# A change to a kernel

A Trainium2 kernel in raw Bass. Each change is traced through the code before it is run; then its result is given, and at the end why.

## The inputs

The reference program's inputs, by name, type and shape:

~~~text
L0_attn_x: float32 [4, 1024, 256]
L0_attn_W_Q: float32 [512, 256]
L0_attn_W_K: float32 [512, 256]
L0_attn_W_V: float32 [512, 256]
L0_attn_W_g_w: float32 [512, 256]
L0_attn_W_g_b: float32 [512]
L0_attn_W_O: float32 [256, 512]
L0_attn_decay_log: float32 [8]
L0_ffn_gate_w: float32 [8, 256]
L0_ffn_gate_up_proj: float32 [8, 2048, 256]
L0_ffn_down_proj: float32 [8, 256, 1024]
L1_attn_Wq: float32 [256, 256]
L1_attn_bq: float32 [256]
L1_attn_Wk: float32 [256, 256]
L1_attn_bk: float32 [256]
L1_attn_Wv: float32 [256, 256]
L1_attn_bv: float32 [256]
L1_ffn_w_gate: float32 [704, 256]
L1_ffn_w_up: float32 [704, 256]
L1_ffn_w_down: float32 [256, 704]
~~~

## The kernel

This version passes the check below. Parts that the changes do not touch are left out, as marked.

~~~python
from contextlib import ExitStack
import concourse.bass as bass
from concourse import mybir
F32 = mybir.dt.float32
F32R = mybir.dt.float32r
U32 = mybir.dt.uint32
I32 = mybir.dt.int32
ALU = mybir.AluOpType
ACT = mybir.ActivationFunctionType
AX = mybir.AxisListType
P = 128
B, SEQ, DM = 4, 1024, 256
NT = B * SEQ // P
NC = SEQ // P
KD = DM // P
NH, DK = 8, 64
HD = NH * DK
NM = HD // P
HV = DK + 1
NE, FI = 8, 1024
BLK = 512
NBLK = (2 * B * SEQ + NE * (BLK - 1)) // BLK
STR = B * SEQ + BLK
TOPK = 32
FF = 704
QB = 16
LN_EPS = 1e-5
DEN_EPS = 1e-6
GONE = -3.0e38
class Steps:
    def __init__(self, sem, per_round):
        self.sem, self.per_round, self.base, self.n = sem, per_round, 0, 0
    def begin(self, base):
        self.base, self.n = base, 0
    def one(self):
        self.n += 1
        return 1
    def value(self):
        return self.base + self.n
class Shared:
    def __init__(self, ins):
        self.x = ins["x"]
        self.xT = ins["xT"]
        self.decay_log = ins["decay_log"]
        self.gupT = ins["gupT"]
        self.downT = ins["downT"]
        self.Wq1T = ins["Wq1T"]
        self.Wk1T = ins["Wk1T"]
        self.Wv1T = ins["Wv1T"]
# ... lines 50 to 55 left out
def build_constants(nc, g):
    with ExitStack() as ctx:
        def sem(name):
            return ctx.enter_context(nc.semaphore(name))
        def sb(name, shape, dt=F32):
            return ctx.enter_context(nc.sbuf_tensor(name, shape, dt))
# ... lines 62 to 69 left out
        after = sb("after", [P, P])
        left = sb("left", [P, 1])
        with nc.Block() as block:
# ... lines 73 to 79 left out
            def _(pool):
# ... lines 81 to 86 left out
                nc.gpsimd.iota(left[:, :], [[0, 1]], base=P - 1, channel_multiplier=-1,
# ... lines 88 to 108 left out
            def _(dve):
# ... lines 110 to 125 left out
                nc.vector.tensor_scalar(lng[:, :], softp[:, :], -1.0, None, ALU.mult).then_inc(clamped, 1)
                nc.vector.tensor_scalar(lnf[0:DK, :], softp[0:DK, 0:NH:2], -1.0, None, ALU.mult)
                nc.vector.tensor_scalar(lnf[DK:P, :], softp[DK:P, 1:NH:2], -1.0, None,
                                        ALU.mult).then_inc(clamped, 1)
            @block.scalar
            def _(act):
                act.wait_ge(clamped, 1)
                nc.scalar.activation(softp[:, :], decay[:, :], ACT.Exp, scale=-1.0).then_inc(lng_ready, 1)
                act.wait_ge(lng_ready, 1)
                nc.scalar.activation(softp[:, :], softp[:, :], ACT.Ln, bias=1.0).then_inc(lng_ready, 1)
                act.wait_ge(clamped, 4)
                for h in range(NH):
                    last = nc.scalar.activation(g.decay_mask[:, h, :], rel[:, :], ACT.Exp,
                                                scale=lng[:, h:h + 1])
                last.then_inc(table, 1)
                for m in range(NM):
                    nc.scalar.activation(g.q_decay[:, m, :], after[:, :], ACT.Exp, scale=lnf[:, m:m + 1])
                nc.scalar.activation(g.k_decay[:, :], lng[:, :], ACT.Exp, scale=left[:, 0:1])
                nc.scalar.activation(g.chunk_decay[:, :], lnf[:, :], ACT.Exp,
                                     scale=float(P)).then_inc(table, 1)
                act.wait_ge(table, 2)
def stage_linear_attention(nc, g):
    with ExitStack() as ctx:
        def sem(name):
            return ctx.enter_context(nc.semaphore(name))
        def sb(name, shape, dt=F32):
            return ctx.enter_context(nc.sbuf_tensor(name, shape, dt))
# ... lines 153 to 167 left out
        add = sb("add", [P, 2, 4 * HV])
        pre = sb("pre", [P, B, DM])
        x1 = sb("x1", [P, B, DM])
        x1T = sb("x1T", [P, B, KD, P])
        stats = sb("stats", [P, B, 6])
        mv = sb("mv", [P, B, 2])
        vare = sb("vare", [P, B])
# ... lines 175 to 180 left out
        best = sb("best", [P, B, 8])
# ... lines 182 to 191 left out
        pause = sb("pause", [P, 1])
# ... lines 193 to 205 left out
        dve_step, y_done = sem("dve_step"), sem("y_done")
        var_ready, rstd_done, x1_done = sem("var_ready"), sem("rstd_done"), sem("x1_done")
# ... lines 208 to 227 left out
        with nc.Block() as block:
            @block.sync
            def _(sp):
                def one(c, first):
                    if not first:
                        sp.wait_ge(tanh_done, c * B)
                    sp.dma_start(xT[:, :, :], g.xT[c]).then_inc(xT_in, 16)
                    if not first:
                        sp.wait_ge(var_ready, c)
                    sp.dma_start(xin[:, :, :], g.x_rows[c]).then_inc(x_in, 16)
# ... lines 238 to 241 left out
            def _(pe):
# ... lines 243 to 302 left out
                def scores(c, b, first):
# ... lines 304 to 317 left out
                    for i in range(NM):
                        for odd in range(2):
                            rows = slice(DK * odd, DK * odd + DK)
# ... lines 321 to 362 left out
                def one(c, first, last):
                    if not last:
                        project(c, first)
                    if not first:
                        output(c)
                    if not last:
                        scores(c, 0, first)
                        scores(c, 1, first)
                        values(c, 0, first)
                    if not first:
                        turn_x1(c)
                    if not last:
                        scores(c, 2, first)
                        values(c, 1, first)
                    if not first:
                        logits(c)
                    if not last:
                        scores(c, 3, first)
                        values(c, 2, first)
                    if not first:
                        ranks(c)
                    if not last:
                        values(c, 3, first)
                rounds(pe, one)
            @block.scalar
            def _(act):
                def project(c, first):
                    for u in range(2 * NM):
# ... lines 391 to 393 left out
                        nc.scalar.activation(neg_relu[:, k, :], pj[k][:, :], ACT.Relu,
                                             scale=-1.0).then_inc(relu_done, 1)
# ... lines 396 to 398 left out
                        nc.scalar.activation(expu[:, k, :], neg_relu[:, k, :], ACT.Exp,
                                             scale=-1.0).then_inc(exp_done, 1)
                    for b in range(B):
# ... lines 402 to 409 left out
                        nc.scalar.activation(gate_t[:, b, :], gate_z[:, b, :], ACT.Tanh,
                                             scale=0.5).then_inc(tanh_done, 1)
                def output(c):
                    for b in range(B):
                        k = b % 2
                        act.wait_ge(tr_full[k], tr_use(c, b // 2) + 1)
                        nc.scalar.copy(yT[:, b, :], tr[k][:, :]).then_inc(tr_free[k], 1)
                def turn_x1(c):
# ... lines 418 to 421 left out
                    nc.scalar.copy(g.rows[:, bass.ds(c * B - B, B), :], x1[:, :, :]).then_inc(kept_done, 1)
# ... lines 423 to 425 left out
                def one(c, first, last):
                    if not last:
                        project(c, first)
                    if not first:
                        output(c)
                        turn_x1(c)
                        router(c)
                rounds(act, one)
            @block.vector
            def _(dve):
# ... lines 436 to 453 left out
                def add_residual(c):
# ... lines 455 to 464 left out
                    dve.wait_ge(dve_step, steps.value())
# ... lines 466 to 469 left out
                    dve.wait_ge(dve_step, steps.value())
                    nc.vector.tensor_scalar(vare[:, :], mv[:, :, 1], LN_EPS, None, ALU.add).then_inc(var_ready, 1)
                def normalise(c):
                    dve.wait_ge(rstd_done, c)
                    if not (isinstance(c, int) and c == 1):
                        dve.wait_ge(sent, c * 32 * B - 32 * B)
                        dve.wait_ge(kept_done, c - 1)
                        for k in range(2):
                            dve.wait_ge(tr_full[k], tr_use(c - 1, 3) + 1 if isinstance(c, int) else c * 5 - 4)
                    for b in range(B):
                        last = nc.vector.tensor_scalar(x1[:, b, :], pre[:, b, :], mv[:, b, 0:1],
                                                       rstd[:, b:b + 1], ALU.subtract, ALU.mult)
                    last.then_inc(x1_done, 1)
                def heads(c, b, first):
# ... lines 484 to 487 left out
                    nc.vector.tensor_tensor(k_dec[:, b, :].rearrange("p (h d) -> p h d", d=DK),
                                            tr[k][:, :].rearrange("p (h d) -> p h d", d=DK),
                                            g.k_decay[:, :].unsqueeze(2).to_broadcast([P, NH, DK]),
                                            ALU.mult).then_inc(tr_free[k], 1)
                    for odd in range(2):
# ... lines 493 to 495 left out
                        nc.vector.tensor_tensor(probs[:, b % 2, odd:NH:2, :],
                                                sc[odd][:, :].rearrange("p (h i) -> p h i", i=P),
                                                g.decay_mask[:, odd:NH:2, :],
                                                ALU.mult).then_inc(sc_free[odd], 1)
                def divide(c, b, first):
                    dve.wait_ge(tanh_done, c * B + b + 1)
                    for half in range(2):
# ... lines 503 to 505 left out
                        nc.vector.tensor_scalar(den[:, 0, hs], heads_of[:, :, DK], DEN_EPS, 2.0,
                                                ALU.add, ALU.mult).then_inc(dve_step, steps.one())
                        dve.wait_ge(dve_step, steps.value())
                        nc.vector.reciprocal(den[:, 1, hs], den[:, 0, hs]).then_inc(dve_step, steps.one())
                        dve.wait_ge(dve_step, steps.value())
                        if half == 0 and not first:
                            dve.wait_ge(tr_full[b % 2], tr_use(c, b // 2) + 1)
                        nc.vector.tensor_tensor(
                            y[:, b, :].rearrange("p (h d) -> p h d", d=DK)[:, hs, :], heads_of[:, :, 0:DK],
                            den[:, 1, hs].unsqueeze(2).to_broadcast([P, 4, DK]),
                            ALU.mult).then_inc(av_free, 1)
                    dve.wait_ge(av_free, c * 2 * B + 2 * b + 2)
                    nc.vector.scalar_tensor_tensor(out=y[:, b, :], in0=gate_t[:, b, :], scalar=1.0,
                                                   in1=y[:, b, :], op0=ALU.add,
                                                   op1=ALU.mult).then_inc(y_done, 1)
                    for half in range(2):
# ... lines 522 to 525 left out
                        nc.vector.tensor_tensor(add[:, half, :], st[:, 0:4 * HV], g.diag[:, :],
                                                ALU.mult).then_inc(st_free, 1)
# ... lines 528 to 626 left out
                nc.vector.memset(pause[:, :], 0.0).then_inc(begun, 1)
                rounds(dve, one)
            @block.gpsimd
            def _(pool):
                def decay_q(c, first):
                    for m in range(NM):
# ... lines 633 to 636 left out
                        nc.gpsimd.tensor_tensor(q_dec[:, m, :].rearrange("p (b i) -> p b i", i=P),
                                                qk[:, m, :].rearrange("p (b i) -> p b i", i=P),
                                                g.q_decay[:, m, :].unsqueeze(1).to_broadcast([P, B, P]),
                                                ALU.mult).then_inc(qdec_done, 1)
                def spread(c):
                    pool.wait_ge(var_ready, c)
                    nc.gpsimd.tensor_tensor(rstd[:, :], vare[:, :], g.neg_half[:, 0:B],
                                            ALU.pow).then_inc(rstd_done, 1)
                def carry(c, b):
# ... lines 646 to 648 left out
                    nc.gpsimd.tensor_tensor(state, state,
                                            g.chunk_decay[:, :].unsqueeze(2).to_broadcast([P, NM, 2 * HV]),
                                            ALU.mult).then_inc(state_step, 1)
                    pool.wait_ge(state_step, n + 1)
                    for half in range(2):
                        pool.wait_ge(st_free, c * 2 * B + 2 * b + half + 1)
                        part = g.state[:, b, 4 * HV * half:4 * HV * (half + 1)]
                        nc.gpsimd.tensor_tensor(part, part, add[:, half, :], ALU.add).then_inc(state_step, 1)
# ... lines 657 to 666 left out
                def one(c, first, last):
                    if not last:
                        decay_q(c, first)
                    if not first:
                        spread(c)
                    if not last:
                        for b in range(B - 1):
                            carry(c, b)
                    if not first:
                        send(c)
                    if not last:
                        carry(c, B - 1)
# ... lines 679 to 682 left out
        def sem(name):
            return ctx.enter_context(nc.semaphore(name))
        def sb(name, shape, dt=F32):
            return ctx.enter_context(nc.sbuf_tensor(name, shape, dt))
# ... lines 687 to 761 left out
def stage_experts(nc, g):
    with ExitStack() as ctx:
        def sem(name):
            return ctx.enter_context(nc.semaphore(name))
        def sb(name, shape, dt=F32):
            return ctx.enter_context(nc.sbuf_tensor(name, shape, dt))
# ... lines 768 to 787 left out
        turned, x_hi_done, x_lo_done = sem("turned"), sem("x_hi_done"), sem("x_lo_done")
# ... lines 789 to 796 left out
        with nc.Block() as block:
            @block.sync
            def _(sp):
                def load(i, first):
                    row = sp.value_load(g.blk_row[0:1, bass.ds(i, 1)], min_val=0, max_val=NE * STR)
                    sp.wait_ge(turned, i * 2)
# ... lines 803 to 818 left out
            def _(pe):
                def turn(i):
                    pe.wait_ge(xs_in, i * 16 + 16)
                    pe.wait_ge(x_lo_done, i * 2)
                    for d in range(KD):
# ... lines 824 to 826 left out
                        mm.then_inc(turned, 1)
# ... lines 828 to 857 left out
                def one(i, more):
                    up(i)
                    if more:
                        turn(i + 1)
                    down(i)
# ... lines 863 to 865 left out
            def _(act):
                def cut_up(i, m):
                    if m % (NMF // 2) == 0:
                        act.wait_ge(up_in[m // (NMF // 2)], i * 16 + 16)
                    nc.scalar.copy(up_hi[:, m, :], up_raw[:, m * PIECE:(m + 1) * PIECE]).then_inc(up_hi_done, 1)
# ... lines 871 to 874 left out
                def cut_x(i):
                    for d in range(KD):
                        act.wait_ge(turned, i * 2 + d + 1)
                        nc.scalar.copy(x_hi[:, d, :], turn_ps[d][:, :]).then_inc(x_hi_done, 1)
                def cut_h(i, m):
# ... lines 880 to 882 left out
                    nc.scalar.copy(h_hi[:, m, :], h[:, m % 2, :]).then_inc(h_hi_done, 1)
                def one(i, more):
                    for m in range(NMF + 1):
                        if m < NMF:
                            act.wait_ge(gate_full, i * NMF + m + 1)
                            act.wait_ge(gate_free, i * NMF + m + 1)
                            nc.scalar.activation(tanh[:, m % 2, :], gate_ps[m % 2][:, :], ACT.Tanh,
                                                 scale=0.5).then_inc(tanh_done, 1)
# ... lines 891 to 914 left out
            def _(dve):
# ... lines 916 to 924 left out
                def one(i, more):
                    for m in range(NMF + 1):
                        if m < NMF:
                            dve.wait_ge(tanh_done, i * NMF + m + 1)
                            nc.vector.scalar_tensor_tensor(out=silu[:, m % 2, :], in0=tanh[:, m % 2, :], scalar=1.0,
                                                           in1=gate_ps[m % 2][:, :], op0=ALU.add,
                                                           op1=ALU.mult).then_inc(gate_free, 1)
                            dve.wait_ge(up_full, i * NMF + m + 1)
                            dve.wait_ge(gate_free, i * NMF + m + 3)
                            nc.vector.scalar_tensor_tensor(out=h[:, m % 2, :], in0=silu[:, m % 2, :], scalar=0.5,
                                                           in1=up_ps[m % 2][:, :], op0=ALU.mult,
                                                           op1=ALU.mult).then_inc(up_free, 1)
                        if m:
                            rest_h(i, m - 1)
                    if more:
                        rest_x(i + 1)
# ... lines 941 to 958 left out
def stage_combine(nc, g):
    with ExitStack() as ctx:
        def sem(name):
            return ctx.enter_context(nc.semaphore(name))
        def sb(name, shape, dt=F32):
            return ctx.enter_context(nc.sbuf_tensor(name, shape, dt))
# ... lines 965 to 970 left out
        pre = sb("pre2", [P, B, DM])
        x2 = sb("x2", [P, B, DM])
        x2T = sb("x2T", [P, KD, B * P])
        stats, mv = sb("stats2", [P, B, 6]), sb("mv2", [P, B, 2])
        vare, rstd, pause = sb("vare2", [P, B]), sb("rstd2", [P, B]), sb("pause2", [P, 1])
# ... lines 976 to 979 left out
        combined, dve_step = sem("combined"), sem("dve_step2")
        var_ready, rstd_done, x2_done = sem("var_ready2"), sem("rstd_done2"), sem("x2_done")
        turned, turn_free, kept = sem("turned2"), sem("turn_free2"), sem("kept2")
# ... lines 983 to 989 left out
        with nc.Block() as block:
# ... lines 991 to 997 left out
            def _(pool):
                def one(c, s, j, first):
                    if not first:
                        pool.wait_ge(gathered[s], j * 128)
                    nc.gpsimd.tensor_copy(slot_u[:, s, :], g.slot_of[:, bass.ds(c * 2 * B, 2 * B)]
                                          ).then_inc(slots_ready, 1)
                    pool.wait_ge(slots_ready, c + 1)
                    if not first:
                        pool.wait_ge(combined, c - 1)
                    nc.gpsimd.tensor_tensor(pause_pool[:, :], g.neg_half[:, 0:1], g.neg_half[:, 1:2], ALU.add)
                    for a in range(2 * B):
                        nc.gpsimd.indirect_dma_start(
                            out=y[:, s, a, :], out_offset=None, in_=g.expert_out,
                            in_offset=bass.IndirectOffsetOnAxis(ap=slot_u[:, s, a:a + 1], axis=0)
                        ).then_inc(gathered[s], 16)
                    if not (first and s == 0):
                        spread(c)
                def spread(c):
                    pool.wait_ge(var_ready, c)
                    nc.gpsimd.tensor_tensor(rstd[:, :], vare[:, :], g.neg_half[:, 0:B],
                                            ALU.pow).then_inc(rstd_done, 1)
                rounds(pool, one)
                spread(NC)
            @block.vector
            def _(dve):
                steps = Steps(dve_step, 3)
                def one(c, s, j, first):
                    steps.begin(c * steps.per_round)
                    dve.wait_ge(gathered[s], j * 128 + 128)
                    for b in range(B):
                        last = nc.vector.scalar_tensor_tensor(
                            out=pre[:, b, :], in0=y[:, s, 2 * b, :], scalar=g.share[:, c * B + b, 0:1],
                            in1=g.rows[:, c * B + b, :], op0=ALU.mult, op1=ALU.add)
                    last.then_inc(dve_step, steps.one())
                    dve.wait_ge(dve_step, steps.value())
                    for b in range(B):
                        last = nc.vector.scalar_tensor_tensor(
                            out=pre[:, b, :], in0=y[:, s, 2 * b + 1, :], scalar=g.share[:, c * B + b, 1:2],
                            in1=pre[:, b, :], op0=ALU.mult, op1=ALU.add)
                    last.then_inc(combined, 1)
                    dve.wait_ge(combined, c + 1)
                    for b in range(B):
                        last = nc.vector.bn_stats(stats[:, b, :], pre[:, b, :])
                    last.then_inc(dve_step, steps.one())
                    dve.wait_ge(dve_step, steps.value())
                    nc.vector.memset(pause[:, :], 0.0)
                    for b in range(B):
                        last = nc.vector.bn_aggr(mv[:, b, :], stats[:, b, :])
                    last.then_inc(dve_step, steps.one())
                    dve.wait_ge(dve_step, steps.value())
                    nc.vector.tensor_scalar(vare[:, :], mv[:, :, 1], LN_EPS, None, ALU.add).then_inc(var_ready, 1)
                    assert steps.n == steps.per_round
                    dve.wait_ge(rstd_done, c + 1)
                    dve.wait_ge(turned, c * KD)
                    dve.wait_ge(kept, c)
                    for b in range(B):
                        last = nc.vector.tensor_scalar(x2[:, b, :], pre[:, b, :], mv[:, b, 0:1],
                                                       rstd[:, b:b + 1], ALU.subtract, ALU.mult)
                    last.then_inc(x2_done, 1)
                    for k in range(2):
                        dve.wait_ge(v_full, c * 2 + k + 1)
                        nc.vector.tensor_tensor(g.v[:, bass.ds(c * B + 2 * k, 2), :],
                                                v_ps[k][:, :].rearrange("p (b n) -> p b n", b=2),
                                                bv[:, :].unsqueeze(1).to_broadcast([P, 2, DM]),
# ... lines 1062 to 1064 left out
            def _(pe):
                def one(c, s, j, first):
                    pe.wait_ge(x2_done, c + 1)
                    pe.wait_ge(turn_free, c * KD)
                    for d in range(KD):
# ... lines 1070 to 1072 left out
                        mm.then_inc(turned, 1)
# ... lines 1074 to 1095 left out
            def _(act):
                def one(c, s, j, first):
                    for d in range(KD):
                        act.wait_ge(turned, c * KD + d + 1)
                        nc.scalar.copy(x2T[:, d, :], turn_ps[d][:, :]).then_inc(turn_free, 1)
                    nc.scalar.copy(g.rows[:, bass.ds(c * B, B), :], x2[:, :, :]).then_inc(kept, 1)
                    for n in range(2 * KD):
                        f = n % KD
                        act.wait_ge(qk_full, c * 2 * KD + n + 1)
                        src = qk_ps[n % 2][:, :].rearrange("p (b i) -> p b i", b=B)
                        if n < KD:
                            nc.scalar.activation(g.q[:, f, bass.ds(c * B, B), :], src, ACT.Identity,
                                                 bias=bq[:, f:f + 1]).then_inc(qk_free, 1)
                        else:
                            nc.scalar.activation(g.k[:, f, :, bass.ds(c * P, P)], src, ACT.Identity,
                                                 bias=bk[:, f:f + 1]).then_inc(qk_free, 1)
                act.wait_ge(weights_in, 96)
                rounds(act, one)
def stage_sparse_attention(nc, g):
    with ExitStack() as ctx:
        def sem(name):
            return ctx.enter_context(nc.semaphore(name))
# ... lines 1118 to 1124 stand in the diff
        total, share = sb("total", [P, 2]), sb("share1", [P, 2])
# ... lines 1126 to 1135 stand in the diff
        def tiles(eng, one):
            for b in range(B):
                one(b, b, True)
            with eng.Fori(1, NC) as c:
                for b in range(B):
                    one(c * B + b, b, False)
        with nc.Block() as block:
            @block.scalar
            def _(act):
                def query(t, b, first):
                    if not first or b >= 2:
                        act.wait_ge(scored, t - 1)
                    nc.scalar.copy(q_now[:, b % 2, :, :], g.q[:, :, t, :]).then_inc(q_ready, 1)
                def turn(t):
                    for k in range(2):
                        act.wait_ge(turned, t * 2 + k + 1)
                        if k == 0:
# ... lines 1153 to 1160 stand in the diff
                turn(NT - 1)
            @block.tensor
            def _(pe):
                def score(t, b, first):
# ... lines 1165 to 1171 stand in the diff
                                                  g.k[:, d, b, half * 512:(half + 1) * 512],
                                                  start=(d == 0), stop=(d == KD - 1))
                    mm.then_inc(scored, 1)
                def weigh(t, b, first):
                    s = b % 2
                    pe.wait_ge(selected, t + 1)
                    for k in range(2):
                        pe.wait_ge(turn_free, t * 2)
                        for i in range(4):
                            n = 4 * k + i
                            mm = nc.tensor.transpose(turn_ps[k][:, i * P:(i + 1) * P],
                                                     kept[:, s, n * P:(n + 1) * P], g.ident[:, :])
                        mm.then_inc(turned, 1)
                    pe.wait_ge(out_free, t)
                    for n in range(NC):
                        if n % 4 == 0:
                            pe.wait_ge(turn_free, t * 2 + n // 4 + 1)
                        mm = nc.tensor.matmul(out_ps[:, :], keptT[:, n, :], g.v[:, n * B + b, :],
                                              start=(n == 0), stop=(n == NC - 1))
                    mm.then_inc(out_full, 1)
                def one(t, b, first):
                    score(t, b, first)
                    if not (first and b == 0):
                        weigh(t - 1, (b - 1) % B, first)
                tiles(pe, one)
# ... lines 1197 to 1270 stand in the diff
    RG = 88
    NR = FF // RG
    NKF = (FF + P - 1) // P
    LASTK = FF - (NKF - 1) * P
    HALF = FF // 2
    with ExitStack() as ctx:
        def sem(name):
            return ctx.enter_context(nc.semaphore(name))
        def sb(name, shape, dt=F32):
            return ctx.enter_context(nc.sbuf_tensor(name, shape, dt))
        gateT, upT, downT = sb("gateT", [P, KD, FF]), sb("upT", [P, KD, FF]), sb("w_downT", [P, NKF, DM])
        raw = [sb("raw_gate", [RG, NR * DM]), sb("raw_up", [RG, NR * DM]), sb("raw_down", [P, KD * FF])]
        wa, wm = sb("wa", [P, NR * DM]), sb("wm", [P, NR * DM])
        wscale, wover = sb("wscale", [P, P]), sb("wover", [P, P])
        xa, xm, xq = sb("xa", [P, DM]), sb("xm", [P, DM]), sb("xq", [P, DM])
        xscale, xover = sb("xscale", [P, DM // QB]), sb("xover", [P, DM // QB])
        ha, hm, hq = sb("ha", [P, 2, FF]), sb("hm", [P, 2, FF]), sb("hq", [P, 2, FF])
# ... lines 1288 to 1290 left out
        pre, stats, mv = sb("pre4", [P, DM]), sb("stats4", [P, 6]), sb("mv4", [P, 2])
        vare, rstd, pause = sb("vare4", [P, 1]), sb("rstd4", [P, 1]), sb("pause4", [P, 1])
# ... lines 1293 to 1299 left out
        step, pool_step, ln_step = sem("step4"), sem("pool_step4"), sem("ln_step4")
# ... lines 1301 to 1304 left out
        y_full, y_added, var_ready, rstd_done = sem("y4_full"), sem("y_added"), sem("var_ready4"), sem("rstd_done4")
        finished, stored = sem("finished4"), sem("stored4")
# ... lines 1307 to 1310 left out
        def spread_out(scale, rows, n):
            return scale[0:rows, 0:n].unsqueeze(2).to_broadcast([rows, n, QB])
        def rounds(eng, one):
            for t in range(4):
                one(t, t % 2, lambda n: n <= t, True)
            with eng.Fori(2, NT // 2 - 1) as j:
                for s in range(2):
                    one(2 * j + s, s, lambda n: True, True)
            for t in range(NT - 2, NT):
                one(t, t % 2, lambda n: True, t < NT - 1)
        with nc.Block() as block:
            @block.sync
            def _(sp):
# ... lines 1324 to 1328 left out
                with sp.Fori(0, NC) as c:
                    sp.wait_ge(finished, c * B + B)
                    sp.dma_start(g.out_rows[c], g.rows[:, bass.ds(c * B, B), :]).then_inc(stored, 16)
                sp.wait_ge(stored, 16 * NC)
            @block.vector
            def _(dve):
                steps = Steps(step, 10)
                def scaled(src, a, m, scale, over, rows, cols, done):
                    n = cols // QB
                    nc.vector.tensor_reduce(scale[0:rows, 0:n], by_block(src), AX.X, ALU.max,
                                            apply_absolute_value=True).then_inc(step, steps.one())
                    dve.wait_ge(step, steps.value())
                    nc.vector.tensor_scalar(scale[0:rows, 0:n], scale[0:rows, 0:n], SIXTH, 1e-12,
                                            ALU.mult, ALU.max).then_inc(step, steps.one())
                    dve.wait_ge(step, steps.value())
                    nc.vector.reciprocal(over[0:rows, 0:n], scale[0:rows, 0:n]).then_inc(step, steps.one())
                    dve.wait_ge(step, steps.value())
                    a, m = a[0:rows, 0:cols], m[0:rows, 0:cols]
                    nc.vector.tensor_tensor(by_block(a), by_block(src), spread_out(over, rows, n),
                                            ALU.mult).then_inc(step, steps.one())
                    dve.wait_ge(step, steps.value())
                    nc.vector.tensor_scalar(m.bitcast(I32), a.bitcast(I32), 0x7F800000, None,
                                            ALU.bitwise_and).then_inc(step, steps.one())
                    dve.wait_ge(step, steps.value())
                    nc.vector.tensor_scalar(m, m, 1.0, MAGIC, ALU.max, ALU.mult).then_inc(done, 1)
                def scale_x(t):
                    dve.wait_ge(xq_done, t)
                    scaled(g.rows[:, t, :], xa, xm, xscale, xover, P, DM, x_scaled)
                def act_h(t, s):
                    dve.wait_ge(tanh_done, t + 1)
                    nc.vector.scalar_tensor_tensor(out=silu[:, :].rearrange("p (a n) -> p a n", a=2),
                                                   in0=tanh[:, :].rearrange("p (a n) -> p a n", a=2), scalar=1.0,
                                                   in1=halves(gate_ps), op0=ALU.add,
                                                   op1=ALU.mult).then_inc(silu_done, 1)
                    dve.wait_ge(up_full, t + 1)
                    dve.wait_ge(silu_done, t + 1)
                    nc.vector.scalar_tensor_tensor(out=h[:, :].rearrange("p (a n) -> p a n", a=2),
                                                   in0=silu[:, :].rearrange("p (a n) -> p a n", a=2), scalar=0.5,
                                                   in1=halves(up_ps), op0=ALU.mult,
                                                   op1=ALU.mult).then_inc(h_done, 1)
                    dve.wait_ge(h_done, t + 1)
                    if not (isinstance(t, int) and t < 2):
                        dve.wait_ge(hq_done, t - 1)
                    scaled(h[:, :], ha[:, s, :], hm[:, s, :], hscale[:, s, :], hover, P, FF, h_scaled)
                def finish(t):
                    dve.wait_ge(y_full, t + 1)
                    dve.wait_ge(finished, t)
                    nc.vector.tensor_tensor(pre[:, :], y_ps[:, :], g.rows[:, t, :], ALU.add).then_inc(y_added, 1)
                    dve.wait_ge(y_added, t + 1)
                    nc.vector.bn_stats(stats[:, :], pre[:, :]).then_inc(ln_step, 1)
                    dve.wait_ge(ln_step, t * 2 + 1)
                    nc.vector.memset(pause[:, :], 0.0)
                    nc.vector.bn_aggr(mv[:, :], stats[:, :]).then_inc(ln_step, 1)
                    dve.wait_ge(ln_step, t * 2 + 2)
                    nc.vector.tensor_scalar(vare[:, :], mv[:, 1:2], LN_EPS, None, ALU.add).then_inc(var_ready, 1)
                def normalise(t):
                    dve.wait_ge(rstd_done, t + 1)
                    nc.vector.tensor_scalar(g.rows[:, t, :], pre[:, :], mv[:, 0:1], rstd[:, 0:1],
                                            ALU.subtract, ALU.mult).then_inc(finished, 1)
                def one(t, s, back, more):
                    steps.begin(t * 10 + 20)
                    if back(3):
                        finish(t - 3)
                    if more:
                        scale_x(t + 1)
                    act_h(t, s)
                    if back(3):
                        normalise(t - 3)
                    assert steps.n == (10 if more else 5)
                steps.begin(0)
                for k in range(3):
# ... lines 1400 to 1402 left out
                    rows, cols = raw[k].shape
# ... lines 1404 to 1411 left out
            def _(pool):
                steps = Steps(pool_step, 4)
                def rounded(a, m, scale, out, rows, cols, done):
                    a, m = a[0:rows, 0:cols], m[0:rows, 0:cols]
                    nc.gpsimd.tensor_tensor(a, a, m, ALU.add).then_inc(pool_step, steps.one())
                    pool.wait_ge(pool_step, steps.value())
                    nc.gpsimd.tensor_tensor(a, a, m, ALU.subtract).then_inc(pool_step, steps.one())
                    pool.wait_ge(pool_step, steps.value())
                    nc.gpsimd.tensor_tensor(by_block(out), by_block(a), spread_out(scale, rows, cols // QB),
                                            ALU.mult).then_inc(done, 1)
# ... lines 1422 to 1425 left out
                def one(t, s, back, more):
                    steps.begin(t * 4 + 8)
                    if back(3):
                        spread(t - 3)
                    if more:
                        round_x(t + 1)
                    pool.wait_ge(h_scaled, t + 1)
                    if not (isinstance(t, int) and t < 2):
                        pool.wait_ge(h_turned, t - 1)
                    rounded(ha[:, s, :], hm[:, s, :], hscale[:, s, :], hq[:, s, :], P, FF, hq_done)
                def spread(t):
                    pool.wait_ge(var_ready, t + 1)
                    nc.gpsimd.tensor_tensor(rstd[:, :], vare[:, :], g.neg_half[:, 0:1],
                                            ALU.pow).then_inc(rstd_done, 1)
                steps.begin(0)
                for k in range(3):
                    pool.wait_ge(w_scaled, k + 1)
                    rows, cols = raw[k].shape
# ... lines 1444 to 1450 left out
            def _(pe):
                def turn_weights():
# ... lines 1453 to 1467 left out
                    for r in range(KD):
                        pe.wait_ge(w_kept, n)
                        for k in range(NKF):
                            rows = P if k < NKF - 1 else LASTK
# ... lines 1472 to 1492 left out
                def down(t, s):
                    pe.wait_ge(hq_done, t + 1)
                    pe.wait_ge(hT_done, t)
                    for k in range(NKF):
                        rows = P if k < NKF - 1 else LASTK
# ... lines 1498 to 1502 left out
                    for k in range(NKF):
                        rows = P if k < NKF - 1 else LASTK
# ... lines 1505 to 1507 left out
                def one(t, s, back, more):
                    gate_up(t)
                    if back(2):
                        down(t - 2, s)
# ... lines 1512 to 1516 left out
            def _(act):
# ... lines 1518 to 1522 left out
                def one(t, s, back, more):
                    act.wait_ge(x_turned, t + 1)
                    nc.scalar.copy(xqT[:, :, :], turnx_ps[:, 0:KD * P].rearrange("p (d i) -> p d i", i=P)
                                   ).then_inc(xT_done, 1)
                    act.wait_ge(gate_full, t + 1)
                    act.wait_ge(silu_done, t)
                    nc.scalar.activation(tanh[:, :].rearrange("p (a n) -> p a n", a=2), halves(gate_ps), ACT.Tanh,
                                         scale=0.5).then_inc(tanh_done, 1)
                    if back(2):
                        act.wait_ge(h_turned, t - 1)
                        keep(hT_done)
# ... lines 1534 to 1553 left out
        def sb(name, shape, dt=F32):
            return ctx.enter_context(nc.sbuf_tensor(name, shape, dt))
# ... lines 1556 to 1561 left out
        g.rows = sb("rows", [P, NT, DM])
        g.share = sb("share", [P, NT, 2])
# ... lines 1564 to 1606 left out
def lay_out(inputs):
    import numpy as np
    def cut(w):
        rows, cols = w.shape
# ... lines 1611 to 1641 left out
~~~

## The check

Each version is built for the chip and then run in the instruction-level simulator with its race detector on. The run must end, and the outputs must be finite and agree with the reference within bounds. A version can fail by a data race, a semaphore race, a deadlock, NaN or inf, wrong values, a read of memory that it has not written, or a refusal by the build. The simulator fills memory that was never written with NaN and refuses most reads of bytes that still belong to an earlier tile.

## Change 1, to the kernel above

~~~diff
--- before.py
+++ after.py
@@ -1118,7 +1118,8 @@
         def sb(name, shape, dt=F32):
             return ctx.enter_context(nc.sbuf_tensor(name, shape, dt))
         q_now = sb("q_now", [P, 2, KD, P])
-        left = sb("scores_left", [P, SEQ])
+        left = sb("scores_left", [P, 2, SEQ])
+        scores = sb("scores", [P, 2, SEQ])
         kept = sb("kept", [P, 2, SEQ])
         keptT = sb("keptT", [P, NC, P])
         best = sb("best32", [P, 2, TOPK])
@@ -1126,10 +1127,12 @@
         pre = sb("pre3", [P, DM])
         stats, mv = sb("stats3", [P, 6]), sb("mv3", [P, 2])
         vare, rstd, pause = sb("vare3", [P, 1]), sb("rstd3", [P, 1]), sb("pause3", [P, 1])
+        pause_ln, gone = sb("pause_ln", [P, 1]), sb("gone", [P, 1])
         score_ps = [ctx.enter_context(nc.psum_tensor(f"score_ps{k}", [P, SEQ], F32)) for k in range(2)]
         turn_ps = [ctx.enter_context(nc.psum_tensor(f"turn3_ps{k}", [P, 512], F32)) for k in range(2)]
         out_ps = ctx.enter_context(nc.psum_tensor("out_ps", [P, DM], F32))
-        q_ready, scored, selected = sem("q_ready"), sem("scored"), sem("selected")
+        q_ready, scored, scores_in = sem("q_ready"), sem("scored"), sem("scores_in")
+        taken, gone_set, marked, selected = sem("taken"), sem("gone_set"), sem("marked"), sem("selected")
         turned, turn_free, out_full, out_free = sem("turned3"), sem("turn_free3"), sem("out_full"), sem("out_free")
         ln_step = sem("ln_step")
         dve_step, var_ready, rstd_done, finished = sem("dve_step3"), sem("var_ready3"), sem("rstd_done3"), sem("finished")
@@ -1153,8 +1156,14 @@
                             act.wait_ge(out_full, t)
                         nc.scalar.copy(keptT[:, 4 * k:4 * k + 4, :],
                                        turn_ps[k][:, :].rearrange("p (n i) -> p n i", n=4)).then_inc(turn_free, 1)
+                def keep_scores(t, b, first):
+                    act.wait_ge(scored, t + 1)
+                    if not first or b >= 2:
+                        act.wait_ge(selected, t - 1)
+                    nc.scalar.copy(scores[:, b % 2, :], score_ps[b % 2][:, :]).then_inc(scores_in, 1)
                 def one(t, b, first):
                     query(t, b, first)
+                    keep_scores(t, b, first)
                     if not (first and b == 0):
                         turn(t - 1)
                 tiles(act, one)
@@ -1165,7 +1174,7 @@
                     s = b % 2
                     pe.wait_ge(q_ready, t + 1)
                     if not first or b >= 2:
-                        pe.wait_ge(selected, t - 1)
+                        pe.wait_ge(scores_in, t - 1)
                     for half in range(2):
                         for d in range(KD):
                             mm = nc.tensor.matmul(score_ps[s][:, half * 512:(half + 1) * 512], q_now[:, s, d, :],
@@ -1197,74 +1206,99 @@
                 weigh(NT - 1, B - 1, False)
             @block.vector
             def _(dve):
-                steps = Steps(dve_step, 11)
-                def select(t, b, first):
-                    s = b % 2
-                    dve.wait_ge(scored, t + 1)
-                    now = score_ps[s][:, :]
-                    for r in range(TOPK // 8):
-                        eight = best[:, s, 8 * r:8 * r + 8]
-                        if r == 0:
-                            pausing(t)
-                        nc.vector.max(eight, now).then_inc(dve_step, steps.one())
-                        dve.wait_ge(dve_step, steps.value())
-                        pausing(t)
-                        nc.vector.match_replace(out=left[:, :], in_to_replace=eight, in_values=now,
-                                                imm_value=GONE).then_inc(dve_step, steps.one())
-                        dve.wait_ge(dve_step, steps.value())
-                        if r < TOPK // 8 - 1:
-                            pausing(t)
-                        now = left[:, :]
-                    if not (first and b == 0):
-                        finish(t - 1, (b - 1) % 2)
-                    if not first or b >= 2:
-                        dve.wait_ge(turned, t * 2 - 2)
-                    nc.vector.scalar_tensor_tensor(out=kept[:, s, :], in0=left[:, :], scalar=GONE,
-                                                   in1=score_ps[s][:, :], op0=ALU.is_equal,
-                                                   op1=ALU.mult).then_inc(selected, 1)
-                    nc.vector.tensor_reduce(total[:, s:s + 1], best[:, s, :], AX.X,
-                                            ALU.add).then_inc(dve_step, steps.one())
-                    dve.wait_ge(dve_step, steps.value())
-                    nc.vector.tensor_scalar(total[:, s:s + 1], total[:, s:s + 1], 1e-10, None,
-                                            ALU.add).then_inc(dve_step, steps.one())
-                    dve.wait_ge(dve_step, steps.value())
-                    nc.vector.reciprocal(share[:, s:s + 1], total[:, s:s + 1]).then_inc(dve_step, steps.one())
+                steps = Steps(dve_step, 10)
                 def pausing(t):
                     if not isinstance(t, int):
                         nc.vector.memset(pause[:, :], 0.0)
-                def finish(t, s):
-                    dve.wait_ge(out_full, t + 1)
-                    dve.wait_ge(finished, t)
-                    dve.wait_ge(dve_step, (t + 1) * steps.per_round)
-                    nc.vector.scalar_tensor_tensor(out=pre[:, :], in0=out_ps[:, :], scalar=share[:, s:s + 1],
-                                                   in1=g.rows[:, t, :], op0=ALU.mult,
-                                                   op1=ALU.add).then_inc(out_free, 1)
-                    dve.wait_ge(out_free, t + 1)
-                    nc.vector.bn_stats(stats[:, :], pre[:, :]).then_inc(ln_step, 1)
-                    dve.wait_ge(ln_step, t * 2 + 1)
-                    nc.vector.memset(pause[:, :], 0.0)
-                    nc.vector.bn_aggr(mv[:, :], stats[:, :]).then_inc(ln_step, 1)
-                    dve.wait_ge(ln_step, t * 2 + 2)
-                    nc.vector.tensor_scalar(vare[:, :], mv[:, 1:2], LN_EPS, None, ALU.add).then_inc(var_ready, 1)
+                def finish(t, s, part):
+                    if part == 0:
+                        dve.wait_ge(out_full, t + 1)
+                        dve.wait_ge(finished, t)
+                        dve.wait_ge(dve_step, t * 10 + 10)
+                        nc.vector.scalar_tensor_tensor(out=pre[:, :], in0=out_ps[:, :],
+                                                       scalar=share[:, s:s + 1], in1=g.rows[:, t, :],
+                                                       op0=ALU.mult, op1=ALU.add).then_inc(out_free, 1)
+                    elif part == 1:
+                        dve.wait_ge(out_free, t + 1)
+                        nc.vector.bn_stats(stats[:, :], pre[:, :]).then_inc(ln_step, 1)
+                    elif part == 2:
+                        dve.wait_ge(ln_step, t * 2 + 1)
+                        nc.vector.memset(pause_ln[:, :], 0.0)
+                        nc.vector.bn_aggr(mv[:, :], stats[:, :]).then_inc(ln_step, 1)
+                    elif part == 3:
+                        dve.wait_ge(ln_step, t * 2 + 2)
+                        nc.vector.tensor_scalar(vare[:, :], mv[:, 1:2], LN_EPS, None, ALU.add).then_inc(var_ready, 1)
                 def normalise(t):
                     dve.wait_ge(rstd_done, t + 1)
                     nc.vector.tensor_scalar(g.rows[:, t, :], pre[:, :], mv[:, 0:1], rstd[:, 0:1],
                                             ALU.subtract, ALU.mult).then_inc(finished, 1)
                 def one(t, b, first):
-                    steps.begin(t * steps.per_round)
-                    select(t, b, first)
-                    assert steps.n == steps.per_round
-                    if not (first and b == 0):
-                        normalise(t - 1)
+                    steps.begin(t * 10)
+                    s = b % 2
+                    behind = not first or b >= 2
+                    dve.wait_ge(scores_in, t + 1)
+                    now = scores[:, s, :]
+                    for r in range(TOPK // 8):
+                        eight = best[:, s, 8 * r:8 * r + 8]
+                        if r == 0 and behind:
+                            dve.wait_ge(selected, t - 1)
+                        pausing(t)
+                        nc.vector.max(eight, now).then_inc(dve_step, steps.one())
+                        found = steps.value()
+                        if behind and r < 2:
+                            finish(t - 2, s, 2 * r)
+                        if r == TOPK // 8 - 1:
+                            dve.wait_ge(dve_step, found)
+                            nc.vector.tensor_reduce(total[:, s:s + 1], best[:, s, :], AX.X,
+                                                    ALU.add).then_inc(dve_step, steps.one())
+                        else:
+                            dve.wait_ge(dve_step, found)
+                        pausing(t)
+                        nc.vector.match_replace(out=left[:, s, :], in_to_replace=eight, in_values=now,
+                                                imm_value=GONE).then_inc(
+                            taken if r == TOPK // 8 - 1 else dve_step, 1)
+                        if r < TOPK // 8 - 1:
+                            steps.one()
+                            if behind and r < 2:
+                                finish(t - 2, s, 2 * r + 1)
+                            dve.wait_ge(dve_step, steps.value())
+                        now = left[:, s, :]
+                    dve.wait_ge(dve_step, steps.value())
+                    nc.vector.tensor_scalar(total[:, s:s + 1], total[:, s:s + 1], 1e-10, None,
+                                            ALU.add).then_inc(dve_step, steps.one())
+                    if behind:
+                        normalise(t - 2)
+                    dve.wait_ge(dve_step, steps.value())
+                    nc.vector.reciprocal(share[:, s:s + 1], total[:, s:s + 1]).then_inc(dve_step, steps.one())
+                    assert steps.n == 10, steps.n
                 tiles(dve, one)
-                finish(NT - 1, (B - 1) % 2)
-                normalise(NT - 1)
+                for t in range(NT - 2, NT):
+                    for part in range(4):
+                        finish(t, t % 2, part)
+                    normalise(t)
             @block.gpsimd
             def _(pool):
-                with pool.Fori(0, NT) as t:
+                def spread(t):
                     pool.wait_ge(var_ready, t + 1)
                     nc.gpsimd.tensor_tensor(rstd[:, :], vare[:, :], g.neg_half[:, 0:1],
                                             ALU.pow).then_inc(rstd_done, 1)
+                def one(t, b, first):
+                    s = b % 2
+                    if not first or b >= 2:
+                        spread(t - 2)
+                        pool.wait_ge(turned, t * 2 - 2)
+                    pool.wait_ge(taken, t + 1)
+                    nc.gpsimd.tensor_tensor(kept[:, s, :], left[:, s, :], gone[:, 0:1].to_broadcast([P, SEQ]),
+                                            ALU.is_equal).then_inc(marked, 1)
+                    pool.wait_ge(marked, t + 1)
+                    pool.wait_ge(scores_in, t + 1)
+                    nc.gpsimd.tensor_tensor(kept[:, s, :], kept[:, s, :], scores[:, s, :],
+                                            ALU.mult).then_inc(selected, 1)
+                nc.gpsimd.memset(gone[:, :], GONE).then_inc(gone_set, 1)
+                pool.wait_ge(gone_set, 1)
+                tiles(pool, one)
+                for t in range(NT - 2, NT):
+                    spread(t)
 def stage_fp4_ffn(nc, g):
     MAGIC = 1.5 * 2.0 ** 22
     SIXTH = (1.0 + 2.0 ** -22) / 6.0
~~~

### Trace

1. Diff by hunk.
 - Buffers: `left` becomes `[P, 2, SEQ]`. New SBUF tensors are `scores [P, 2, SEQ]`, `pause_ln [P, 1]` and `gone [P, 1]`. New semaphores are `scores_in`, `taken`, `gone_set` and `marked`.
 - ACT: new `keep_scores` copies `score_ps[b % 2]` to `scores[:, b % 2, :]`, between `query(t)` and `turn(t - 1)`.
 - PE: `score` waits on `scores_in >= t - 1` in place of `selected >= t - 1`.
 - DVE: 10 steps per tile instead of 11. Selection reads `scores`, `finish` is cut into four parts that run for tile t-2, and `normalise(t - 2)` follows. The final multiply leaves DVE, and a tail handles tiles 30 and 31.
 - Pool: the `Fori(0, NT)` loop becomes `tiles`, with `spread(t - 2)`, an `is_equal` into `kept`, a multiply that increments `selected`, and a tail of two spreads.

2. Space. Growth is 4 KiB for `left` and 8 KiB for `scores`, plus two small tensors. The visible large operands at this stage (`g.rows`, `g.v`, `g.q`, `g.k`) take 32 KiB each by their indices. The stage's own `q_now` 2, `left` 8, `scores` 8, `kept` 8, `keptT` 4 and `pre` 1 give 31 KiB. That is about 159 KiB of the roughly 208 usable. Other residents stand in left-out lines, so no exact total can be formed. PSUM is unchanged: 4 banks for scores, 2 for `turn_ps`, 1 for `out_ps`.

3. PE reuse of `score_ps`. Does anything still read it besides ACT? The removed `scalar_tensor_tensor` and `now = score_ps[s]` were the DVE readers, and both are gone. For t=2 PE waits for `scores_in >= 1`, which is the copy of tile 0 from slot 0. For t=17 it waits for 16, which covers tile 15 in slot 1. While ACT copies slot s, PE may write the other slot, which lies in other banks. The pair is separated.

4. ACT overwriting `scores[s]` at tile t. Readers of tile t-2 are DVE `max` and `match_replace` at r=0, and the Pool multiply. ACT waits `selected >= t - 1`, reached by Pool's multiply of tile t-2. That multiply follows `taken >= t-1`, and DVE had waited on `dve_step` past both r=0 readers before issuing the last `match_replace`. All three readers are complete.

5. DVE step count. Four `max`, three `match_replace` (r=0..2), one reduce, one add and one reciprocal make 10. The fourth `match_replace` increments `taken`. The assertion holds and `t * 10` is the right base. At r=3 the `max` gives n=8 (values 1, 3, 5, 7 belong to `max`, so it is n=7) and needs recounting.

6. Correction of the count in step 5: max 1, replace 2, max 3, replace 4, max 5, replace 6, max 7, reduce 8, add 9, reciprocal 10. `found` at r=3 is base+7, waited on before both the reduce and the `match_replace`. After the loop the wait is base+8, so `total` is present for the in-place add. The wait at base+9 precedes the reciprocal. Only DVE increments `dve_step`, and no wait can be met by a different increment.

7. `left` and `best` between tiles. The `match_replace` at r=0 writes `left[:, s, :]`, which Pool read for tile t-2. `dve.wait_ge(selected, t - 1)` at r=0 precedes it. The same wait implies `taken`, so the last `match_replace` of t-2 has read `best[:, s, :]`. The reduce of t-2 was waited on by that tile's add. For r≥1 the operation is in place on `left`, as before, with `dve_step` waits around each one; reading `left` at r=1 is after r=0 wrote it.

8. `finish(t-2, s, part)`. The parts come as 0 after max r=0, 1 after replace r=0, 2 after max r=1, 3 after replace r=1. At t=2 they handle tile 0: `out_full >= 1`, `finished >= 0`, `dve_step >= 10`. The last covers tile 0's reciprocal, so `share[:, 0:1]` is ready. The slot matches because t and t-2 have the same parity.
 - `pre`: overwritten only after `finished >= t-2`, so `normalise(t-3)` has read it, as well as `mv` and `rstd`.
 - `stats`: the earlier `bn_aggr` was waited on by part 3 (`ln_step >= 2t+2` for its tile).
 - `vare`: Pool's read for t-3 precedes `rstd_done`, which `normalise(t-3)` waited for.
 - `share[s]`: rewritten at the tile's end, after part 1 waited for `out_free`.
 The Trainium skill's page on the Vector engine says the pipeline flush does not make a same-engine read after write safe. Every such pair here has a semaphore: `out_free` for `pre`, `ln_step` for `stats` and `mv`.

9. `pausing`. Formerly a memset preceded each `max` and `match_replace` in the dynamic loop. Now it is issued before each of them too. `pause` and `pause_ln` are read by nothing shown.

10. Pool operands. `left`, `gone`, `kept` and `scores` are all SBUF, so the ban on PSUM operands is kept. `gone` is written by the memset and waited on with `gone_set >= 1` before `tiles`. Is `is_equal` in a Pool `tensor_tensor` accepted? The Trainium skill does not say which compare forms the build takes; the kernel shows add, subtract, mult and pow there. That stays a small risk. The broadcast `gone[:, 0:1]` to `[P, SEQ]` is a step-0 read of a size-1 dimension. Both engines encode the same `GONE` constant in fp32, so equality gives 1.0 exactly at the replaced entries, and the product equals the former result.

11. Pool ordering. `kept[s]` at tile t was read by PE transposes of tile t-2, and `pool.wait_ge(turned, t * 2 - 2)` equals 2(t-1), all transposes of tiles 0..t-2. The multiply waits `marked >= t+1`, so the in-place read sees the mask. `rstd` written by `spread(t-2)` could meet the read in `normalise(t-3)`; `var_ready >= t-1` comes from part 3, after part 0 waited `finished >= t-2`, which orders it.

12. Deadlock, start. ACT one(1) waits `scored >= 2`; PE issues score(1) before weigh(0), and `query(1)` has raised `q_ready`. ACT then runs turn(0), and PE weigh(0) needs `selected >= 1`, which Pool reaches from DVE tile 0. DVE tile 2 waits for `out_full >= 1`, produced by weigh(0) in PE one(1), which needs nothing from DVE tile 2.

13. Deadlock, middle (t=16). DVE part 0 for tile 14 needs weigh(14) in PE one(15). That needs `selected >= 15`, `turn_free` up to 30 from ACT turn(14) in ACT one(15), and `out_free >= 14` from tile 13's part 0 in DVE one(15). ACT one(15) reaches turn(14) after keep_scores(15), needing `selected >= 14`. Pool one(16) starts with spread(14), fed by DVE part 3 at r=1, then waits `taken >= 17`, while DVE reaches `taken` before `normalise(14)`. No edge points forward.

14. Tail. DVE finishes 30 and 31; Pool's loop has spread 0..29 and its tail does 30 and 31. PE weigh(31) and ACT turn(31) are outside the loops. `finish(31)` waits `finished >= 31`, which `normalise(30)` gives, and `dve_step >= 320`, the exact total of 32 tiles.

15. Names. Whether `taken`, `marked` or `scores` clash with names in other stages stands in left-out lines and is not guessed at.

16. Weighing. No race, cycle or uninitialised read was found. The riskiest new access is ACT overwriting `scores` while DVE and Pool have been reading the slot, closed by `act.wait_ge(selected, t - 1)`. The residual risk is a build refusal of the Pool compare or of space. The forecast is that the version should pass.

Verdict before the run: it passes the check (chance of passing: 87 in 100).

### Result

The version was refused by the build.

~~~text
AssertionError: tensor_tensor on nc.gpsimd: is_equal with in0 dt.float32, in1 dt.float32 and out dt.float32 has no Pool-engine datapath: with a floating-point out the Pool engine runs only pow, or add, subtract and mult on floating-point inputs (neuron-cc: NCC_IBIR766 "the Pool engine only supports pow/add/subtract/mult for float TensorTensor", or NCC_IXCG966 / NCC_IXCG083 when in0 is a 32- or 64-bit integer); use nc.vector.tensor_tensor
  line 1279, in stage_sparse_attention: @block.gpsimd
  line 1299, in _: tiles(pool, one)
  line 1141, in tiles: one(b, b, True)
  line 1291, in one: nc.gpsimd.tensor_tensor(kept[:, s, :], left[:, s, :], gone[:, 0:1].to_broadcast([P, SEQ]),
~~~

## Trying a fix

Step 10 asked whether this `is_equal` would be accepted and passed it; the AssertionError refuses it: fp32 in0, in1 and out at line 1291, Pool runs only pow, add, subtract, mult. The mask must come from subtract and mult, with a replacement value whose reciprocal is a normal fp32 number.

~~~diff
--- before.py
+++ after.py
@@ -1256,5 +1256,5 @@
                         pausing(t)
                         nc.vector.match_replace(out=left[:, s, :], in_to_replace=eight, in_values=now,
-                                                imm_value=GONE).then_inc(
+                                                imm_value=-2.0 ** 100).then_inc(
                             taken if r == TOPK // 8 - 1 else dve_step, 1)
                         if r < TOPK // 8 - 1:
@@ -1289,11 +1289,14 @@
                         pool.wait_ge(turned, t * 2 - 2)
                     pool.wait_ge(taken, t + 1)
-                    nc.gpsimd.tensor_tensor(kept[:, s, :], left[:, s, :], gone[:, 0:1].to_broadcast([P, SEQ]),
-                                            ALU.is_equal).then_inc(marked, 1)
-                    pool.wait_ge(marked, t + 1)
                     pool.wait_ge(scores_in, t + 1)
+                    nc.gpsimd.tensor_tensor(kept[:, s, :], left[:, s, :], scores[:, s, :],
+                                            ALU.subtract).then_inc(marked, 1)
+                    pool.wait_ge(marked, t * 2 + 1)
+                    nc.gpsimd.tensor_tensor(kept[:, s, :], kept[:, s, :], gone[:, 0:1].to_broadcast([P, SEQ]),
+                                            ALU.mult).then_inc(marked, 1)
+                    pool.wait_ge(marked, t * 2 + 2)
                     nc.gpsimd.tensor_tensor(kept[:, s, :], kept[:, s, :], scores[:, s, :],
                                             ALU.mult).then_inc(selected, 1)
-                nc.gpsimd.memset(gone[:, :], GONE).then_inc(gone_set, 1)
+                nc.gpsimd.memset(gone[:, :], -2.0 ** -100).then_inc(gone_set, 1)
                 pool.wait_ge(gone_set, 1)
                 tiles(pool, one)
~~~

Unselected entries subtract to zero; selected ones give exactly -2^100 while scores stay below 2^75 in magnitude, and the factor -2^-100 turns that into 1. Only fp32 subtract and mult remain on Pool. `marked` now counts two per tile, each waited on before the in-place read. No buffer grows. The remaining risk is a race or another refusal that the early assertion hid. Chance of passing: 85 in 100.

The patched version passed the check.

The run confirms that the two hunks together pass; neither was tested alone, and the patched version was not run on a chip. The patch cures the fault and keeps the selection product on Pool, with one more Pool operation per tile. "The mask must come from subtract and mult" is too strong: the message itself offers `nc.vector.tensor_tensor`. "Only fp32 subtract and mult remain on Pool" is false: `spread` keeps `ALU.pow`.

## Why change 1 failed

The rule is the build's, and the message is its source: on Pool a `tensor_tensor` with a floating-point out is limited by its ALU operation and the dtype of its inputs; the operands here all lie in SBUF, so their memory is not the reason. Before the change the comparison stood on the Vector engine, as `op0=ALU.is_equal` of `nc.vector.scalar_tensor_tensor`. The builder meets the moved call on the first trip of `tiles(pool, one)`, so no semaphore order matters.

On a chip. The build refuses this version, so no program exists and nothing reaches a chip.

The trace in hindsight. Step 10 met the deciding line and left it as "a small risk". Its argument that equality gives 1.0 exactly assumes that the instruction can be built. Step 16 named the refusal as residual risk, yet ranked the overwrite of `scores` as the riskiest access.

The printed code gave a strong hint, which step 10 noted without giving it weight: the float `tensor_tensor` calls printed on Pool use add, subtract, mult or pow, and the comparison that the change removed stood in a `nc.vector` call. The hint is not a proof; the rule itself comes from the message.

Step 5 put n=8 beside n=7 for the last `max`; step 6 recounted it correctly as 7. The patched version relies on steps 7 and 11, which hold: the waits on `selected` and `turned` that they name still protect `left` and `kept`, now with three Pool operations on `kept` per tile instead of two.

To carry over. When a change moves a floating-point elementwise operation from the Vector engine to Pool, check the ALU operation itself as well as the operand memories: by the message, a Pool `tensor_tensor` with a float out allows only pow, or add, subtract and mult on float inputs.
